# Key RMS normalisation in the second cross-attention: epsilon folded into the sum of squares, the mean step dropped, the key gain rescaled

A Trainium2 kernel in raw Bass, reviewed for correctness before it was run.

## The reference

~~~python
import numpy as np
import jax
import jax.numpy as jnp
def _softmax(x, axis=-1):
    return jax.nn.softmax(x, axis=axis)
def _gelu(x):
    return jax.nn.gelu(x, approximate=True)
def _silu(x):
    return jax.nn.silu(x)
def _sigmoid(x):
    return jax.nn.sigmoid(x)
def _layernorm(x, axis=-1, eps=1e-05):
    m = jnp.mean(x, axis=axis, keepdims=True)
    v = jnp.var(x, axis=axis, keepdims=True)
    return (x - m) / jnp.sqrt(v + eps)
def _scatter_add(tgt, idx, src, axis=0):
    return tgt.at[idx].add(src)
def _segment_sum(src, seg, n):
    return jax.ops.segment_sum(src, seg, n)
kernel_name = 'mk_flamingo_gated_d2_seqx_r8_aba2fa'
def setup_inputs(seed: int=0):
    np.random.seed(seed)
    _w = jnp.asarray
    def _rec_inputs():
        import jax
        import jax.numpy as jnp
        _rk = jax.random.key(seed)
        x = 7.22e-05 + 1 * jax.random.normal(jax.random.fold_in(_rk, 1), (4, 256, 256), jnp.float32)
        _lenS = 256 - jax.random.randint(jax.random.fold_in(_rk, 7), (4,), 0, max(1, 256 // 4) + 1, jnp.int32)
        _lenS2 = 256 - jax.random.randint(jax.random.fold_in(_rk, 8), (4,), 0, max(1, 256 // 4) + 1, jnp.int32)
        _ctx_1024P = jax.random.normal(jax.random.fold_in(_rk, 11), (4, 16, 128), jnp.float32)
        _ctx_1024c = jax.random.dirichlet(jax.random.fold_in(_rk, 511), 0.3 * jnp.ones((16,), jnp.float32), (4, 256))
        _ctx_1024t = jnp.einsum('bsk,bkd->bsd', _ctx_1024c, _ctx_1024P)
        _ctx_1024t = _ctx_1024t * jax.lax.rsqrt(jnp.mean(jnp.square(_ctx_1024t)) + 1e-12) * 0.953939
        ctx_1024 = 2.81802e-05 + 1.00001 * (_ctx_1024t + 0.3 * jax.random.normal(jax.random.fold_in(_rk, 611), (4, 256, 128), jnp.float32))
        _g = jax.random.normal(jax.random.fold_in(_rk, 9001), (2, 2), jnp.float32)
        _g = jnp.sign(_g) * jnp.maximum(jnp.abs(_g), 1.0) + (_g == 0) * 1.0
        g_xattn = _g[0]
        g_ffn = _g[1]
        return (x, ctx_1024, g_xattn, g_ffn)
    x, ctx_1024, g_xattn, g_ffn = _rec_inputs()
    def _L0_xattn_setup():
        import jax, jax.numpy as jnp
        import numpy as np
        key = jax.random.key(seed)
        ks = jax.random.split(key, 6)
        B, L, N, C, D = (8, 64, 256, 128, 128)
        return {'teacher_logits': jax.random.normal(ks[0], (B, L, N), dtype=jnp.float32), 'teacher_features': jax.random.normal(ks[1], (B, N, C), dtype=jnp.float32), 'Wq': jax.random.normal(ks[2], (D, C), dtype=jnp.float32) * (1.0 / np.sqrt(C)), 'bq': jnp.zeros((D,), dtype=jnp.float32), 'Wk': jax.random.normal(ks[3], (D, C), dtype=jnp.float32) * (1.0 / np.sqrt(C)), 'bk': jnp.zeros((D,), dtype=jnp.float32)}
    _L0_xattn_all = _L0_xattn_setup()
    _L0_xattn_in = {k: v for k, v in _L0_xattn_all.items() if k in ('Wq', 'bq', 'Wk', 'bk')}
    del _L0_xattn_all
    def _L0_ffn_setup():
        import jax, jax.numpy as jnp
        import numpy as np
        HIDDEN = 256
        INTER = 704
        EPS = 1e-05
        def rms_norm(x, g):
            var = jnp.mean(x * x, axis=-1, keepdims=True)
            return x * jax.lax.rsqrt(var + EPS) * g
        def activation_quant(x):
            scale = 127.0 / jnp.clip(jnp.max(jnp.abs(x), axis=-1, keepdims=True), 1e-05, None)
            return jnp.clip(jnp.round(x * scale), -128, 127) / scale
        def weight_quant(w):
            scale = 1.0 / jnp.clip(jnp.mean(jnp.abs(w)), 1e-05, None)
            return jnp.clip(jnp.round(w * scale), -1, 1) / scale
        def ste(x, q):
            return x + jax.lax.stop_gradient(q - x)
        def bit_linear(x, w, g):
            xn = rms_norm(x, g)
            xq = ste(xn, activation_quant(xn))
            wq = ste(w, weight_quant(w))
            return xq @ wq.T
        key = jax.random.key(seed)
        k1, k2, k3 = jax.random.split(key, 3)
        x = jax.random.normal(k1, (4, 256, HIDDEN), dtype=jnp.float32)
        gate_w = jax.random.normal(k2, (2 * INTER, HIDDEN), dtype=jnp.float32) * HIDDEN ** (-0.5)
        down_w = jax.random.normal(k3, (HIDDEN, INTER), dtype=jnp.float32) * INTER ** (-0.5)
        gate_norm_w = jnp.ones((HIDDEN,), dtype=jnp.float32)
        down_norm_w = jnp.ones((INTER,), dtype=jnp.float32)
        return {'x': x, 'gate_w': gate_w, 'down_w': down_w, 'gate_norm_w': gate_norm_w, 'down_norm_w': down_norm_w}
    _L0_ffn_all = _L0_ffn_setup()
    _L0_ffn_in = {k: v for k, v in _L0_ffn_all.items() if k in ('gate_w', 'down_w', 'gate_norm_w', 'down_norm_w')}
    del _L0_ffn_all
    def _L1_xattn_setup():
        import jax, jax.numpy as jnp
        import numpy as np
        EPS = 1e-05
        def rmsnorm(x, g, eps=EPS):
            var = jnp.mean(jnp.square(x), axis=-1, keepdims=True)
            return x * jax.lax.rsqrt(var + eps) * g
        key = jax.random.key(seed)
        ks = jax.random.split(key, 8)
        B, Sq, Skv = (2, 512, 64)
        dim, cdim, H, D = (256, 128, 16, 128)
        inner = H * D
        s = lambda f: 1.0 / np.sqrt(f)
        return {'hidden_states': jax.random.normal(ks[0], (B, Sq, dim), jnp.float32), 'encoder_hidden_states': jax.random.normal(ks[1], (B, Skv, cdim), jnp.float32), 'Wq': jax.random.normal(ks[2], (dim, inner), jnp.float32) * s(dim), 'Wk': jax.random.normal(ks[3], (cdim, inner), jnp.float32) * s(cdim), 'Wv': jax.random.normal(ks[4], (cdim, inner), jnp.float32) * s(cdim), 'Wo': jax.random.normal(ks[5], (inner, dim), jnp.float32) * s(inner), 'gq': jnp.ones((D,), jnp.float32), 'gk': jnp.ones((D,), jnp.float32)}
    _L1_xattn_all = _L1_xattn_setup()
    _L1_xattn_in = {k: v for k, v in _L1_xattn_all.items() if k in ('Wq', 'Wk', 'Wv', 'Wo', 'gq', 'gk')}
    del _L1_xattn_all
    def _L1_ffn_setup():
        import jax, jax.numpy as jnp
        import numpy as np
        H = 256
        E = 64
        I = 64
        SI = 64
        TOP_K = 8
        B, T = (2, 64)
        key = jax.random.key(seed)
        ks = jax.random.split(key, 8)
        s = 0.02
        return {'h': jax.random.normal(ks[0], (B, T, H), jnp.float32), 'gate_w': jax.random.normal(ks[1], (E, H), jnp.float32) * s, 'gu_w': jax.random.normal(ks[2], (E, 2 * I, H), jnp.float32) * s, 'dp_w': jax.random.normal(ks[3], (E, H, I), jnp.float32) * s, 'sh_gate_w': jax.random.normal(ks[4], (SI, H), jnp.float32) * s, 'sh_up_w': jax.random.normal(ks[5], (SI, H), jnp.float32) * s, 'sh_down_w': jax.random.normal(ks[6], (H, SI), jnp.float32) * s, 'sh_gate1_w': jax.random.normal(ks[7], (1, H), jnp.float32) * s}
    _L1_ffn_all = _L1_ffn_setup()
    _L1_ffn_in = {k: v for k, v in _L1_ffn_all.items() if k in ('gate_w', 'gu_w', 'dp_w', 'sh_gate_w', 'sh_up_w', 'sh_down_w', 'sh_gate1_w')}
    del _L1_ffn_all
    return {'x': x, 'ctx_1024': ctx_1024, 'g_xattn': g_xattn, 'g_ffn': g_ffn, 'L0_xattn_Wq': _L0_xattn_in['Wq'], 'L0_xattn_bq': _L0_xattn_in['bq'], 'L0_xattn_Wk': _L0_xattn_in['Wk'], 'L0_xattn_bk': _L0_xattn_in['bk'], 'L0_ffn_gate_w': _L0_ffn_in['gate_w'], 'L0_ffn_down_w': _L0_ffn_in['down_w'], 'L0_ffn_gate_norm_w': _L0_ffn_in['gate_norm_w'], 'L0_ffn_down_norm_w': _L0_ffn_in['down_norm_w'], 'L1_xattn_Wq': _L1_xattn_in['Wq'], 'L1_xattn_Wk': _L1_xattn_in['Wk'], 'L1_xattn_Wv': _L1_xattn_in['Wv'], 'L1_xattn_Wo': _L1_xattn_in['Wo'], 'L1_xattn_gq': _L1_xattn_in['gq'], 'L1_xattn_gk': _L1_xattn_in['gk'], 'L1_ffn_gate_w': _L1_ffn_in['gate_w'], 'L1_ffn_gu_w': _L1_ffn_in['gu_w'], 'L1_ffn_dp_w': _L1_ffn_in['dp_w'], 'L1_ffn_sh_gate_w': _L1_ffn_in['sh_gate_w'], 'L1_ffn_sh_up_w': _L1_ffn_in['sh_up_w'], 'L1_ffn_sh_down_w': _L1_ffn_in['sh_down_w'], 'L1_ffn_sh_gate1_w': _L1_ffn_in['sh_gate1_w']}
def reference(x, ctx_1024, g_xattn, g_ffn, L0_xattn_Wq, L0_xattn_bq, L0_xattn_Wk, L0_xattn_bk, L0_ffn_gate_w, L0_ffn_down_w, L0_ffn_gate_norm_w, L0_ffn_down_norm_w, L1_xattn_Wq, L1_xattn_Wk, L1_xattn_Wv, L1_xattn_Wo, L1_xattn_gq, L1_xattn_gk, L1_ffn_gate_w, L1_ffn_gu_w, L1_ffn_dp_w, L1_ffn_sh_gate_w, L1_ffn_sh_up_w, L1_ffn_sh_down_w, L1_ffn_sh_gate1_w):
    import jax
    import jax.numpy as jnp
    def _L0_xattn_ref(teacher_logits, teacher_features, Wq, bq, Wk, bk):
        import jax, jax.numpy as jnp
        import numpy as np
        query = jnp.einsum('bnc,dc->bnd', teacher_features, Wq) + bq
        key = jnp.einsum('bnc,dc->bnd', teacher_features, Wk) + bk
        energy = jnp.einsum('bnd,bmd->bnm', query, key)
        attention = jax.nn.softmax(energy, axis=-1)
        x_m = jnp.einsum('bln,bmn->blm', teacher_logits, attention)
        return x_m
    def _L0_ffn_ref(x, gate_w, down_w, gate_norm_w, down_norm_w):
        import jax, jax.numpy as jnp
        import numpy as np
        HIDDEN = 256
        INTER = 704
        EPS = 1e-05
        def rms_norm(x, g):
            var = jnp.mean(x * x, axis=-1, keepdims=True)
            return x * jax.lax.rsqrt(var + EPS) * g
        def activation_quant(x):
            scale = 127.0 / jnp.clip(jnp.max(jnp.abs(x), axis=-1, keepdims=True), 1e-05, None)
            return jnp.clip(jnp.round(x * scale), -128, 127) / scale
        def weight_quant(w):
            scale = 1.0 / jnp.clip(jnp.mean(jnp.abs(w)), 1e-05, None)
            return jnp.clip(jnp.round(w * scale), -1, 1) / scale
        def ste(x, q):
            return x + jax.lax.stop_gradient(q - x)
        def bit_linear(x, w, g):
            xn = rms_norm(x, g)
            xq = ste(xn, activation_quant(xn))
            wq = ste(w, weight_quant(w))
            return xq @ wq.T
        y = bit_linear(x, gate_w, gate_norm_w)
        gate, up = jnp.split(y, 2, axis=-1)
        h = gate * jax.nn.sigmoid(gate) * up
        return bit_linear(h, down_w, down_norm_w)
    def _L1_xattn_ref(hidden_states, encoder_hidden_states, Wq, Wk, Wv, Wo, gq, gk):
        import jax, jax.numpy as jnp
        import numpy as np
        EPS = 1e-05
        def rmsnorm(x, g, eps=EPS):
            var = jnp.mean(jnp.square(x), axis=-1, keepdims=True)
            return x * jax.lax.rsqrt(var + eps) * g
        B, Sq, _ = hidden_states.shape
        Skv = encoder_hidden_states.shape[1]
        D = gq.shape[0]
        H = Wq.shape[1] // D
        scale = 1.0 / np.sqrt(D)
        q = (hidden_states @ Wq).reshape(B, Sq, H, D)
        k = (encoder_hidden_states @ Wk).reshape(B, Skv, H, D)
        v = (encoder_hidden_states @ Wv).reshape(B, Skv, H, D)
        q = rmsnorm(q, gq)
        k = rmsnorm(k, gk)
        scores = jnp.einsum('bqhd,bkhd->bhqk', q, k) * scale
        attn = jax.nn.softmax(scores, axis=-1)
        out = jnp.einsum('bhqk,bkhd->bqhd', attn, v)
        out = out.reshape(B, Sq, H * D)
        return out @ Wo
    def _L1_ffn_ref(h, gate_w, gu_w, dp_w, sh_gate_w, sh_up_w, sh_down_w, sh_gate1_w):
        import jax, jax.numpy as jnp
        import numpy as np
        H = 256
        E = 64
        I = 64
        SI = 64
        TOP_K = 8
        B, T = (2, 64)
        Bb, Tt, Hh = h.shape
        x = h.reshape(Bb * Tt, Hh)
        N = x.shape[0]
        logits = x @ gate_w.T
        topv, topi = jax.lax.top_k(logits, TOP_K)
        rw = jax.nn.softmax(topv.astype(jnp.float32), axis=-1).astype(x.dtype)
        W = jnp.zeros((N, E), x.dtype).at[jnp.arange(N)[:, None], topi].set(rw)
        gu = jnp.einsum('nh,eih->nei', x, gu_w)
        gate, up = (gu[..., :I], gu[..., I:])
        inter = jax.nn.silu(gate) * up
        inter_w = inter * W[:, :, None]
        out = jnp.einsum('nei,ehi->nh', inter_w, dp_w)
        sh_inter = jax.nn.silu(x @ sh_gate_w.T) * (x @ sh_up_w.T)
        sh_out = sh_inter @ sh_down_w.T
        sh_g = jax.nn.sigmoid(x @ sh_gate1_w.T)
        out = out + sh_g * sh_out
        return out.reshape(Bb, Tt, Hh)
    x = x + jnp.tanh(g_xattn[0]) * _L0_xattn_ref(_layernorm(x, axis=-1), ctx_1024, L0_xattn_Wq, L0_xattn_bq, L0_xattn_Wk, L0_xattn_bk)
    x = x + jnp.tanh(g_ffn[0]) * _L0_ffn_ref(_layernorm(x, axis=-1), L0_ffn_gate_w, L0_ffn_down_w, L0_ffn_gate_norm_w, L0_ffn_down_norm_w)
    x = x + jnp.tanh(g_xattn[1]) * _L1_xattn_ref(_layernorm(x, axis=-1), ctx_1024, L1_xattn_Wq, L1_xattn_Wk, L1_xattn_Wv, L1_xattn_Wo, L1_xattn_gq, L1_xattn_gk)
    x = x + jnp.tanh(g_ffn[1]) * _L1_ffn_ref(_layernorm(x, axis=-1), L1_ffn_gate_w, L1_ffn_gu_w, L1_ffn_dp_w, L1_ffn_sh_gate_w, L1_ffn_sh_up_w, L1_ffn_sh_down_w, L1_ffn_sh_gate1_w)
    return x
_drawn_inputs = setup_inputs
def setup_inputs(seed=0):
    import zlib
    import numpy as np
    out = dict(_drawn_inputs(seed))
    spreads = {'g_ffn': (-1.0, 0.6),
     'L0_xattn_bq': (0.0, 0.1),
     'L0_xattn_bk': (0.0, 0.8),
     'L0_ffn_gate_norm_w': (1.0, 0.2),
     'L0_ffn_down_norm_w': (1.0, 0.2),
     'L1_xattn_gq': (1.0, 0.592),
     'L1_xattn_gk': (1.0, 0.6)}
    factors = {'L1_ffn_gate_w': 8.0,
     'L1_ffn_gu_w': 8.0,
     'L1_ffn_dp_w': 8.0,
     'L1_ffn_sh_gate_w': 8.0,
     'L1_ffn_sh_up_w': 8.0,
     'L1_ffn_sh_down_w': 8.0,
     'L1_ffn_sh_gate1_w': 8.0}
    for name, (base, spread) in spreads.items():
        noise = np.random.default_rng([zlib.crc32(name.encode()), seed]).standard_normal(out[name].shape)
        drawn = base * np.exp(spread * noise) if base else spread * noise
        out[name] = jnp.asarray(drawn.astype(out[name].dtype))
    for name, factor in factors.items():
        out[name] = (out[name] * factor).astype(out[name].dtype)
    return out
~~~

## The kernel before

This version passed the check below.

Parts that the change does not touch are left out, as marked.

~~~python
from contextlib import ExitStack
import concourse.bass as bass
from concourse import mybir
F32 = mybir.dt.float32
F32R = mybir.dt.float32r
BF16 = mybir.dt.bfloat16
I16 = mybir.dt.int16
ALU = mybir.AluOpType
ACT = mybir.ActivationFunctionType
AX = mybir.AxisListType
P = 128
BATCH, SEQ, HID, CDIM = 4, 256, 256, 128
TOK = BATCH * SEQ
TILES = TOK // P
KH = HID // P
INTER = 704
HALF = INTER // 2
KI = 6
TAIL = INTER - 5 * P
HEADS, D = 16, 128
PAIRS = HEADS // 2
GROUPS = PAIRS * BATCH
EXPERTS, TOPK, EI = 64, 8, 64
EPAIRS = EXPERTS // 2
LOGC = 66
EPS = 1e-5
MAGIC = 12582912.0
CODE = 16384.0
LOWEST = -3.0e38
EARLY = 5
AHEAD = 6
SPLIT = 2
LAST = 28
GAIN = 127.0 / EPS
def flamingo_kernel(nc, x_tok, ctx_tok, ctxT, qk0, bias0, gains, gate_wT, down_wT, down_tail,
                    norm_g1, norm_g2, gqk, head_qk, head_vo, router_w, expert_w, shared_w,
                    shared_down, outT, w_rows):
    with ExitStack() as ctx:
        def sb(name, shape, dt=F32):
            return ctx.enter_context(nc.sbuf_tensor(name, shape, dt))
        def sem(name):
            return ctx.enter_context(nc.semaphore(name))
        pairs = [ctx.enter_context(nc.psum_tensor(f"bank{2 * i}", [P, 2, 512], F32)) for i in range(4)]
# ... lines 44 to 49 left out
        ones_r = sb("ones_r", [P, P], F32R)
        minus_half = sb("minus_half", [P, 8])
        minus_magic = sb("minus_magic", [P, 1])
        minus_code = sb("minus_code", [P, 1])
# ... lines 54 to 81 left out
        amax2 = sb("amax2", [P, TILES])
        gqk_raw = sb("gqk_raw", [P, 2])
        gk = sb("gk", [P, 1])
        ssq = sb("ssq", [P, 2, 8])
        msq = sb("msq", [P, 8])
        rk = sb("rk", [P, 4])
        rq = sb("rq", [P, 4, 4])
        rowmax = sb("rowmax", [P, 2, 2, 2])
# ... lines 90 to 144 left out
        def sf(name, shape, dt=F32):
            return bctx.enter_context(nc.sbuf_tensor(name, shape, dt))
# ... lines 147 to 164 left out
        PIECES = (slice(0, SEQ), slice(SEQ, 2 * SEQ), slice(2 * SEQ, 4 * SEQ))
# ... lines 166 to 177 left out
        def sc(name, shape, dt=F32):
            return cctx.enter_context(nc.sbuf_tensor(name, shape, dt))
# ... lines 180 to 183 left out
        att = sc("att", [P, 2, 2, 2, SEQ])
        k_sq = sc("k_sq", [P, 2, 2, D])
        m_all = sc("m_all", [P, PAIRS, 2, 2, HID], F32R)
        attT_hi = sc("attT_hi", [P, 2, 2, SEQ], F32R)
# ... lines 188 to 193 left out
        ectx.enter_context(nc.sbuf_tensor("ahead_of_m", [P, 8704], F32))
        m_whole = ectx.enter_context(nc.sbuf_tensor("m_whole", [P, PAIRS, 2, 2, HID], F32))
# ... lines 196 to 200 left out
        a_exp, a_Thi, a_rawQ, a_sqQ, a_rawK, a_sqK, a_hiQ, a_hiK, a_Ohi, a_Mhi, a_Whi = (sem(n) for n in (
            "a_exp", "a_Thi", "a_rawQ", "a_sqQ", "a_rawK", "a_sqK", "a_hiQ", "a_hiK", "a_Ohi", "a_Mhi", "a_Whi"))
        v_max, v_shift_c, v_Tlo, v_Y, v_inv, v_Qlo, v_Klo, v_sqK, v_mk, v_mq, v_Olo, v_Mlo, v_gk = (
            sem(n) for n in ("v_max", "v_shift_c", "v_Tlo", "v_Y", "v_inv", "v_Qlo", "v_Klo", "v_sqK", "v_mk",
                             "v_mq", "v_Olo", "v_Mlo", "v_gk"))
        g_rk, g_rq, g_kn, g_att, v_Wlo, g_Wlo = (sem(n) for n in ("g_rk", "g_rq", "g_kn", "g_att", "v_Wlo", "g_Wlo"))
        dctx = ExitStack()
        def sd(name, shape, dt=F32):
            return dctx.enter_context(nc.sbuf_tensor(name, shape, dt))
# ... lines 210 to 229 left out
        GB, UB = 6, 7
        ACC = [[0, 4], [1, 5]]
        SBK, TBK, OBK, YBK, QBK, KBK = [0, 1], [2, 3], 4, 5, 6, 7
# ... lines 233 to 242 left out
        def w_hi(p):
            return front_hi[:, p, :] if p < EARLY else back_hi[:, p - EARLY, :]
        def w_lo(p):
            return front_lo[:, p, :] if p < EARLY else back_lo[:, p - EARLY, :]
        def vo_raw(p):
            return w_keep[:, :, :].rearrange("p a n -> p (a n)")[:, 0:768] if p % 2 else wvo_raw[:, :]
        e_hi, e_lo = front_hi, front_lo
        def e_raw(r):
            return raw[:, r, :] if r < 2 else (wvo_raw, e_more)[r - 2][:, :]
        block = ctx.enter_context(nc.Block())
        def split_mm(pe, out, l_hi, l_lo, r_hi_, r_lo_, start, stop):
# ... lines 254 to 257 left out
        def _(sp):
# ... lines 259 to 272 left out
            sp.dma_start(g2[:, :], norm_g2.partition_broadcast(P)).then_inc(l_g2, 16)
            sp.dma_start(gqk_raw[:, :], gqk).then_inc(l_gqk, 16)
            sp.dma_start(r_raw[:, :, :], router_w).then_inc(l_routed, 16)
            sp.dma_start(s_raw[:, :, :, :], shared_w).then_inc(l_routed, 16)
# ... lines 277 to 348 left out
            def second_half(e, r):
                sp.wait_ge(v_Elo, e + (EPAIRS - 5))
                load_expert(r, e)
                sp.wait_ge(v_mul2, e + (EPAIRS - 3 if isinstance(e, int) and e < 4 else EPAIRS - 1))
                spread_rows(r, e, 1)
            for e in range(16):
                second_half(e, e % 4)
                if e < 12:
                    move_x(2 * e % 4, 1 + e // 2)
                    move_x(2 * e % 4 + 1, 1 + e // 2)
                else:
                    move_x(e % 4, 7)
            with sp.Fori(4, EPAIRS // 4 - 1) as i:
# ... lines 362 to 373 left out
        def _(pool):
            pool.memset(ones[:, :], 1.0).then_inc(pool_const, 1)
            pool.memset(ident[:, :], 0.0).then_inc(pool_const, 1)
            pool.memset(minus_half[:, :], -0.5).then_inc(pool_const, 1)
            pool.memset(minus_magic[:, :], -MAGIC).then_inc(pool_const, 1)
            pool.wait_ge(pool_const, 4)
            pool.affine_select(out=ident[:, :], in_=ident[:, :], compare_op=ALU.not_equal, fill=1.0, base=0,
                               pattern=[[-1, P]], channel_multiplier=1).then_inc(pool_const, 1)
            def power(asked, k, src, dst, n, done):
                pool.wait_ge(asked, k + 1)
                pool.tensor_tensor(dst, src, minus_half[:, 0:n], ALU.pow).then_inc(done, 1)
            def both_w(p):
                pool.wait_ge(l_hqk[p % 2], (p // 2) * 16 + 16)
                link_g(pool, pool.tensor_scalar(w_hi(p), raw[:, p % 2, :], 1.0, 0.0, ALU.mult, ALU.add))
                pool.tensor_tensor(w_lo(p), raw[:, p % 2, :], f(w_hi(p)), ALU.subtract).then_inc(g_Wlo, 1)
            def low_w(p, piece):
# ... lines 390 to 393 left out
            def root_0(b):
                c = slice(2 * b, 2 * b + 2)
                pool.wait_ge(v_pw1, b + 1)
                pool.tensor_scalar(negm[:, c], mv[:, c, 0], -1.0, 0.0, ALU.mult, ALU.add)
                pool.tensor_scalar(vare[:, c], mv[:, c, 1], 1.0, EPS, ALU.mult, ALU.add).then_inc(g_va0, 1)
            def power_0(b):
                c = slice(2 * b, 2 * b + 2)
                pool.wait_ge(g_va0, b + 1)
                pool.tensor_tensor(rstd[:, c], vare[:, c], minus_half[:, 0:2], ALU.pow).then_inc(g_pw1, 1)
            def root_1(b):
                c = slice(2 * b, 2 * b + 2)
                pool.wait_ge(v_pw2, b + 1)
                pool.tensor_scalar(tinyB[:, 0, c], mv[:, c, 1], 1.0 + EPS, EPS * EPS, ALU.mult,
                                   ALU.add).then_inc(g_pw2, 1)
            def power_1(b):
                c = slice(2 * b, 2 * b + 2)
                pool.wait_ge(g_pw2, 2 * b + 1)
                pool.tensor_tensor(tinyB[:, 1, c], tinyB[:, 0, c], minus_half[:, 0:2], ALU.pow).then_inc(g_pw2, 1)
            def root_2(b):
                c = slice(2 * b, 2 * b + 2)
                pool.wait_ge(a_h1, 2 * b + 2)
                pool.tensor_scalar(tinyB[:, 5, c], sumh[:, c], 1.0 / INTER, EPS, ALU.mult, ALU.add).then_inc(g_pw3, 1)
            def power_2(b):
                c = slice(2 * b, 2 * b + 2)
                pool.wait_ge(g_pw3, 2 * b + 1)
                pool.tensor_tensor(tinyB[:, 6, c], tinyB[:, 5, c], minus_half[:, 0:2], ALU.pow).then_inc(g_pw3, 1)
            def root_3(b):
                c = slice(2 * b, 2 * b + 2)
                pool.wait_ge(v_pw1, b + BATCH + 1)
                pool.tensor_scalar(negm[:, c], mv[:, c, 0], -1.0, 0.0, ALU.mult, ALU.add)
                pool.tensor_scalar(vare[:, c], mv[:, c, 1], 1.0, EPS, ALU.mult, ALU.add).then_inc(g_va0, 1)
            def power_3(b):
                c = slice(2 * b, 2 * b + 2)
                pool.wait_ge(g_va0, b + BATCH + 1)
                pool.tensor_tensor(rstd[:, c], vare[:, c], minus_half[:, 0:2], ALU.pow).then_inc(g_pw1, 1)
            def scale_gain(gain, loaded):
                pool.wait_ge(loaded, 16)
                pool.tensor_scalar(gain[:, :], gain[:, :], GAIN, 0.0, ALU.mult, ALU.add).then_inc(g_gain, 1)
            def scale_back_1(b):
                c = slice(2 * b, 2 * b + 2)
                pool.wait_ge(v_sc1, b + 1)
                if b == 0:
                    pool.wait_ge(v_abs, 1)
                    pool.tensor_scalar(wsk[:, 0:1], wsc[:, 0:1], 1.0 / (127.0 * GAIN), 0.0, ALU.mult, ALU.add)
                pool.tensor_tensor(tinyB[:, 8, c], tinyB[:, 3, c], tinyB[:, 1, c], ALU.mult).then_inc(g_sc1, 1)
            def limit_1(b):
                c = slice(2 * b, 2 * b + 2)
                pool.wait_ge(g_sc1, 2 * b + 1)
                pool.tensor_scalar(tinyB[:, 4, c], tinyB[:, 8, c], 127.0, wsk[:, 0:1], ALU.max,
                                   ALU.mult).then_inc(g_sc1, 1)
            def scale_back_2(b):
                c = slice(2 * b, 2 * b + 2)
                pool.wait_ge(v_sc2, 2 * b + 2)
                if b == 0:
                    pool.wait_ge(v_abs, 3)
                    pool.wait_ge(a_tg, 1)
                    pool.tensor_scalar(wsk[:, 1:2], wsc[:, 1:2], 1.0 / (127.0 * GAIN), tg[:, 2:3], ALU.mult, ALU.mult)
                pool.tensor_tensor(tinyB[:, 9, c], amax2[:, c], tinyB[:, 6, c], ALU.mult).then_inc(g_sc2, 1)
            def limit_2(b):
                c = slice(2 * b, 2 * b + 2)
                pool.wait_ge(g_sc2, 2 * b + 1)
                pool.tensor_scalar(tinyB[:, 7, c], tinyB[:, 9, c], 127.0, wsk[:, 1:2], ALU.max,
                                   ALU.mult).then_inc(g_sc2, 1)
            def normalise_0(i):
                pool.wait_ge(g_pw1, i // 2 + 1)
                pool.tensor_scalar(u[:, i, :], x[:, i, :], negm[:, i:i + 1], rstd[:, i:i + 1], ALU.add,
                                   ALU.mult).then_inc(g_u0, 1)
            def normalise_1(i):
                pool.wait_ge(g_pw1, i // 2 + BATCH + 1)
                pool.tensor_scalar(u[:, i, :], x[:, i, :], negm[:, i:i + 1], rstd[:, i:i + 1], ALU.add,
                                   ALU.mult).then_inc(g_u1, 1)
            def round_gate(k):
                pool.wait_ge(v_abs, 2)
                pool.tensor_scalar(gate_raw[:, k, :], gate_raw[:, k, :], wsi[:, 0:1], MAGIC, ALU.mult,
                                   ALU.add).then_inc(g_gr, 1)
            def times_gain(i):
                pool.wait_ge(v_h1, i + 1)
                if i == 0:
                    pool.wait_ge(g_gain, 2)
                pool.tensor_tensor(w2[:, i, :], h_raw[:, i % 2, :], g2[:, :], ALU.mult).then_inc(g_w2, 1)
            def rms_k(n):
                pool.wait_ge(v_mk, n + 1)
                wait(pool, g_kn, n)
                pool.tensor_tensor(rk[:, :], msq[:, 4:8], minus_half[:, 0:4], ALU.pow).then_inc(g_rk, 1)
            def times_rk(n):
                pool.wait_ge(g_rk, n + 1)
                k = k_raw[:, n % 2, :, :, :].rearrange("p t h d -> p (t h) d")
                pool.tensor_tensor(k, k, rk[:, :].unsqueeze(2).broadcast_to([P, 4, D]),
                                   ALU.mult).then_inc(g_kn, 1)
            def rms_q(n):
                wait(pool, a_exp, n * 4 - 12)
                pool.wait_ge(v_mq, n + 1)
                pool.tensor_tensor(rq[:, n % 4, :], msq[:, 0:4], minus_half[:, 0:4], ALU.pow).then_inc(g_rq, 1)
            def normalise_att(n, h):
                pool.wait_ge(v_inv, n * 2 + h + 1)
                a = att[:, n % 2, h, :, :]
                pool.tensor_tensor(a, a, rowinv[:, n % 2, h, :].unsqueeze(2).broadcast_to([P, 2, SEQ]),
                                   ALU.mult).then_inc(g_att, 1)
            pool.wait_ge(pool_const, 5)
            pool.memset(down_raw[TAIL:P, 5, :], 0.0).then_inc(pool_const, 1)
            pool.wait_ge(pool_const, 6)
            pool.memset(minus_code[:, :], -CODE).then_inc(pool_const, 1)
            pool.wait_ge(pool_const, 7)
            pool.tensor_copy(ident_16[:, :], ident[:, :]).then_inc(pool_const, 1)
            def low_ctxT():
                pool.wait_ge(a_ctx, 1)
                pool.tensor_tensor(ctxT_lo[:, :], ctxT_raw[:, :], f(ctxT_hi[:, :]), ALU.subtract).then_inc(g_ctx, 1)
            def low_ctx():
                pool.wait_ge(a_ctx, 2)
                pool.tensor_tensor(ctx_lo[:, :, :], ctx_raw[:, :, :], f(ctx_hi[:, :, :]), ALU.subtract).then_inc(g_ctx, 1)
            low_ctxT()
            root_0(0)
            power_0(0)
            normalise_0(0)
            normalise_0(1)
            root_0(1)
            power_0(1)
            normalise_0(2)
            normalise_0(3)
            root_0(2)
            power_0(2)
            normalise_0(4)
            normalise_0(5)
            scale_gain(g1, l_g1)
            root_0(3)
            power_0(3)
# ... lines 520 to 630 left out
            def shared_gate(half):
                pool.wait_ge(a_wexp, 2 * half + 2)
                wait(pool, t_wk, half)
                link_g(pool, pool.tensor_scalar(shg[:, :], shg[:, :], 0.5, 0.5, ALU.mult, ALU.add))
                link_g(pool, pool.tensor_scalar(shcat[:, :, 0].bitcast(F32R), shg[:, :], 1.0, 0.0, ALU.mult, ALU.add))
                pool.tensor_tensor(shcat[:, :, 1].bitcast(F32R), shg[:, :], shcat[:, :, 0],
                                   ALU.subtract).then_inc(g_sg, 1)
            for g in range(AHEAD, GROUPS):
# ... lines 639 to 644 left out
                if g + 1 < GROUPS and g != 28:
                    for h in range(2 if g + 1 < LAST else 1):
                        normalise_att(g + 1, h)
                if n - 1 < GROUPS:
# ... lines 649 to 685 left out
        def _(pe):
# ... lines 687 to 768 left out
            def turn_q2(i, bk):
                pe.wait_ge(v_r2, i + 1)
                for k in range(KI):
                    n = P if k < 5 else TAIL
                    mm = pe.transpose(bank_16(bk)[0:n, k * P:(k + 1) * P], code(w2[:, i, k * P:k * P + n]),
                                      ident_16[:, :])
                mm.then_inc(t_q2, 1)
            def down(i, bk2):
                pe.wait_ge(a_q2, i + 1)
                for k in range(KI):
                    n = P if k < 5 else TAIL
                    mm = pe.matmul(bank[bk2][:, HID:2 * HID], hT[0:n, i % 2, k, :], down_t[0:n, k, :],
                                   start=k == 0, stop=k == KI - 1)
# ... lines 782 to 785 left out
            def proj_q(n, bk=QBK, fresh=False):
                b, p = n // PAIRS, n % PAIRS
                if b == 0:
                    pe.wait_ge(*((v_Wlo, p + 1) if p < EARLY else (g_Wlo, 3 * (p - EARLY) + 1)))
                if p == 0:
                    pe.wait_ge(c_u, 1 + b)
# ... lines 792 to 799 left out
            def proj_k(n, bk=KBK, fresh=False):
                b, p = n // PAIRS, n % PAIRS
                if b == 0:
                    pe.wait_ge(*((v_Wlo, p + 1) if p < EARLY else (g_Wlo, 3 * (p - EARLY) + 1)))
                if not fresh:
                    wait(pe, a_rawK, n)
# ... lines 806 to 833 left out
            def turn(g, h):
                if g < LAST:
                    pe.wait_ge(g_att, g * 2 + h + 1)
                elif h == 0:
                    pe.wait_ge(g_att, LAST + g + 1)
                else:
                    pe.wait_ge(a_att, (g - LAST) * 2 + 2)
                wait(pe, v_Tlo, g * 2 - 1 + h)
# ... lines 842 to 1280 left out
        def _(act):
# ... lines 1282 to 1306 left out
            def square_k(n, bk):
                act.wait_ge(a_rawK, n + 1)
                for c in range(4):
                    sq = bank[bk][:, c * D:(c + 1) * D]
                    act.activation(sq, sq, ACT.Square,
                                   accum_out=ssq[:, n % 2, 4 + c:5 + c]).then_inc(a_sqK, 1)
            def copy_q1(i, bk):
                act.wait_ge(t_q1, i + 1)
# ... lines 1315 to 1320 left out
            def silu_0(i):
# ... lines 1322 to 1326 left out
                act.activation(silu_g[:, i % 2, :].rearrange("p (c n) -> p c n", c=2), pairs[0][:, :, 0:HALF],
                               ACT.Silu, scale=tinyB[:, 4, i:i + 1]).then_inc(a_s1, 1)
            def square_h(i):
                act.wait_ge(v_h1, i + 1)
# ... lines 1331 to 1342 left out
            def square_q(n, bk=QBK):
                act.wait_ge(a_rawQ, n + 1)
                wait(act, v_mq, n - 1)
                for c in range(4):
                    sq = bank[bk][:, c * D:(c + 1) * D]
                    act.activation(sq, sq, ACT.Square,
                                   accum_out=ssq[:, n % 2, c:c + 1]).then_inc(a_sqQ, 1)
            def raw_k(n, bk=KBK):
                act.wait_ge(t_K, n + 1)
# ... lines 1352 to 1358 left out
            def high_k(n, bk=KBK):
# ... lines 1360 to 1362 left out
                wait(act, t_S, n * 2 - 2)
                act.activation(kh[:, :, n % 2, :], bank4(bk), ACT.Copy, scale=gk[:, 0:1]).then_inc(a_hiK, 1)
            def high_att(g, h):
                act.wait_ge(t_T, g * 2 + h + 1)
# ... lines 1367 to 1372 left out
            def exps(n, h):
                act.wait_ge(v_shift_c, n + 1)
                wait(act, t_T, n * 2 - 2)
                for t in range(2):
                    act.activation(att[:, n % 2, h, t, :], bank4(SBK[h])[:, t, :], ACT.Exp,
                                   bias=shift[:, n % 2, h, t:t + 1], scale=rq[:, n % 4, t * 2 + h:t * 2 + h + 1],
                                   accum_out=rowsum[:, n % 2, h, t:t + 1]).then_inc(a_exp, 1)
            def normalise_att(n):
                act.wait_ge(v_inv, n * 2 + 2)
                for t in range(2):
                    a = att[:, n % 2, 1, t, :]
                    act.activation(a, a, ACT.Copy, scale=rowinv[:, n % 2, 1, t:t + 1]).then_inc(a_att, 1)
            def high_m(p, bk=KBK):
                act.wait_ge(t_M, p + 1)
                if p == 0:
                    act.wait_ge(a_tg, 1)
                if p >= PAIRS - 2:
                    act.wait_ge(a_h1, p + 1)
                act.activation(m_hi[:, p, :, :], bank4(bk), ACT.Copy, scale=tg[:, 1:2]).then_inc(a_Mhi, 1)
            def whole_m(p, bk):
                act.wait_ge(t_M, p + 1)
                act.activation(m_raw[:, p, :, :], bank4(bk), ACT.Copy, scale=tg[:, 1:2]).then_inc(a_Mhi, 1)
            def weight_exps(half):
                act.wait_ge(v_shift, half + 1)
                act.activation(wexp[:, :, :], shifted[:, :, :], ACT.Exp).then_inc(a_wexp, 1)
                act.activation(shg[:, :], logits[:, :, EXPERTS], ACT.Tanh, scale=0.5).then_inc(a_wexp, 1)
            def keep_rows(half, bk):
                act.wait_ge(t_wk, half + 1)
# ... lines 1401 to 1670 left out
            for q in range(2, 24):
                if q == 17:
# ... lines 1673 to 1677 left out
                    split_e(q + 2)
                else:
                    step(q, q % 2, q, q, (q + 2) // 4)
                if q in (8, 11):
# ... lines 1682 to 1695 left out
            for e in range(4):
                q, s = EPAIRS + e, EPAIRS + 2 + e
                silu(e % 2, s, q)
                if e < 2:
                    act.wait_ge(t_F, 2 * e + 2)
                else:
                    act.wait_ge(t_D, q - 1)
                high_inter(e % 2, s)
# ... lines 1704 to 1708 left out
            for r in range(3):
                q = 2 * EPAIRS - 4 + r
                if r < 2:
                    step(r, r % 2, q + 2, q, (q + 2) // 4)
                else:
                    last_steps(r % 2, q + 2, q)
            def last_silu(half, bk, s):
# ... lines 1716 to 1729 left out
        def _(dve):
            T = tinyB
# ... lines 1732 to 1746 left out
            def ask_rstd(i0, i1, asked):
                dve.tensor_scalar(vare[:, i0:i1], mv[:, i0:i1, 1], EPS, None, ALU.add).then_inc(asked, 1)
            def normalise(i0, i1):
                for i in range(i0, i1):
# ... lines 1751 to 1775 left out
            def add_A(b, bk):
# ... lines 1777 to 1779 left out
                xb = x[:, 2 * b:2 * b + 2, :]
                dve.scalar_tensor_tensor(xb, bank4(bk), tg[:, 0:1], xb, ALU.mult, ALU.add).then_inc(v_xA, 1)
            def stats_1(b):
                dve.wait_ge(v_xA, b + 1)
# ... lines 1784 to 1807 left out
            def round_1(i):
                dve.wait_ge(v_sc1, i // 2 + 1)
                dve.tensor_scalar(w1[:, i, :], w1[:, i, :], T[:, 2, i:i + 1], MAGIC + CODE, ALU.mult,
                                  ALU.add).then_inc(v_r1, 1)
            def weight_scale(i, bk, n):
                dve.wait_ge(t_abs, i + 1)
                dve.tensor_scalar(wsc[:, i:i + 1], bank[bk][:, 0:1], 1.0 / n, EPS, ALU.mult,
                                  ALU.max).then_inc(v_abs, 1)
            def inv_scale(i):
                dve.wait_ge(v_abs, 2 * i + 1)
                dve.reciprocal(wsi[:, i:i + 1], wsc[:, i:i + 1]).then_inc(v_abs, 1)
            def round_down():
                dve.wait_ge(v_abs, 4)
                dve.tensor_scalar(down_raw[:, :, :], down_raw[:, :, :], wsi[:, 1:2], MAGIC, ALU.mult,
                                  ALU.add).then_inc(v_dr, 1)
            def low_w(p):
                dve.wait_ge(a_Whi, p + 1)
                dve.tensor_tensor(w_lo(p), raw[:, p % 2, :], f(w_hi(p)), ALU.subtract).then_inc(v_Wlo, 1)
            def times_up_0(i):
                dve.wait_ge(a_s1, i + 1)
                dve.wait_ge(t_z1, i + 1)
                wait(dve, a_h1, i - 1)
                wait(dve, g_w2, i - 1)
                dve.scalar_tensor_tensor(h_raw[:, i % 2, :].rearrange("p (c n) -> p c n", c=2),
                                         pairs[1][:, :, 0:HALF], T[:, 4, i:i + 1],
                                         silu_g[:, i % 2, :].rearrange("p (c n) -> p c n", c=2), ALU.mult,
                                         ALU.mult).then_inc(v_h1, 1)
            def absmax_2(i):
                dve.wait_ge(g_w2, i + 1)
                dve.tensor_reduce(amax2[:, i:i + 1], w2[:, i, :], AX.X, ALU.max,
                                  apply_absolute_value=True).then_inc(v_amax, 1)
            def inv_max_2(b):
                c = slice(2 * b, 2 * b + 2)
                dve.wait_ge(v_amax, 2 * b + 2)
                dve.reciprocal(T[:, 11, c], amax2[:, c]).then_inc(v_sc2, 1)
            def scales_2(b):
                c = slice(2 * b, 2 * b + 2)
                dve.wait_ge(v_sc2, 2 * b + 1)
                dve.wait_ge(g_pw3, 2 * b + 2)
                dve.scalar_tensor_tensor(sc2[:, c], T[:, 11, c], 127.0, T[:, 6, c], ALU.mult,
                                         ALU.min).then_inc(v_sc2, 1)
            def round_2(i):
                dve.wait_ge(v_sc2, i // 2 * 2 + 2)
                dve.tensor_scalar(w2[:, i, :], w2[:, i, :], sc2[:, i:i + 1], MAGIC + CODE, ALU.mult,
                                  ALU.add).then_inc(v_r2, 1)
            def add_down(i, bk2):
                dve.wait_ge(t_y2, i + 1)
                dve.wait_ge(g_sc2, i // 2 * 2 + 2)
                dve.scalar_tensor_tensor(x[:, i, :], bank[bk2][:, HID:2 * HID], T[:, 7, i:i + 1], x[:, i, :],
                                         ALU.mult, ALU.add).then_inc(v_xB, 1)
            def stats_2(i):
                dve.wait_ge(v_xB, i + 1)
                token_stats(i, i + 1, v_st0)
            def aggr_2(i):
                dve.wait_ge(v_st0, i + BATCH + 1)
                ins = token_mean(i, i + 1)
                if i % 2:
                    ins.then_inc(v_pw1, 1)
            def first_mean_k(n):
                dve.wait_ge(a_sqK, n * 4 + 4)
                wait(dve, g_rk, n)
                dve.tensor_scalar(msq[:, 4:8], ssq[:, n % 2, 4:8], 1.0 / D, EPS, ALU.mult, ALU.add).then_inc(v_mk, 1)
            def low_q(n, bk=QBK):
                dve.wait_ge(a_hiQ, n + 1)
                dve.tensor_tensor(ql[:, :, n % 2, :], bank4(bk), f(qh[:, :, n % 2, :]),
                                  ALU.subtract).then_inc(v_Qlo, 1)
            def low_k(n, bk=KBK):
                dve.wait_ge(a_hiK, n + 1)
                dve.scalar_tensor_tensor(kl[:, :, n % 2, :], bank4(bk), gk[:, 0:1], f(kh[:, :, n % 2, :]), ALU.mult,
                                         ALU.subtract).then_inc(v_Klo, 1)
            def mean_k(n):
                dve.wait_ge(a_rawK, n + 1)
                wait(dve, v_sqK, n * 4 - 8)
                wait(dve, v_mk, n - 1)
                for c in range(4):
                    k = k_raw[:, n % 2, c // 2, c % 2, :]
                    dve.tensor_tensor_reduce(out=k_sq[:, c // 2, c % 2, :], in0=k, in1=k, scale=1.0, scalar=0.0,
                                             op0=ALU.mult, op1=ALU.add,
                                             accum_out=ssq[:, n % 2, 4 + c:5 + c]).then_inc(v_sqK, 1)
                wait(dve, g_rk, n)
                dve.wait_ge(v_sqK, n * 4 - 4)
                dve.tensor_scalar(msq[:, 4:8], ssq[:, n % 2, 4:8], 1.0 / D, EPS, ALU.mult, ALU.add).then_inc(v_mk, 1)
            def mean_q(n):
                dve.wait_ge(a_sqQ, n * 4 + 4)
                wait(dve, g_rq, n)
                dve.tensor_scalar(msq[:, 0:4], ssq[:, n % 2, 0:4], 1.0 / D, EPS, ALU.mult, ALU.add).then_inc(v_mq, 1)
            def row_max(n, h):
                dve.wait_ge(t_S, n * 2 + h + 1)
                wait(dve, a_exp, n * 4 - 4)
                dve.tensor_reduce(rowmax[:, n % 2, h, :], bank4(SBK[h]), AX.X, ALU.max,
                                  negate=True).then_inc(v_max, 1)
            def row_shift(n):
                dve.wait_ge(v_max, n * 2 + 2)
                dve.wait_ge(g_rq, n + 1)
                dve.tensor_tensor(shift[:, n % 2, :, :], rowmax[:, n % 2, :, :],
                                  rq[:, n % 4, :].rearrange("p (t h) -> p h t", t=2), ALU.mult).then_inc(v_shift_c, 1)
            def low_att(g, h):
                dve.wait_ge(a_Thi, g * 2 + h + 1)
                dve.tensor_tensor(attT_lo[:, h, :, :], bank4(TBK[h]), f(attT_hi[:, h, :, :]),
                                  ALU.subtract).then_inc(v_Tlo, 1)
            def row_inverse(n, h):
                dve.wait_ge(a_exp, n * 4 + 2 * h + 2)
                dve.reciprocal(rowinv[:, n % 2, h, :], rowsum[:, n % 2, h, :]).then_inc(v_inv, 1)
            def add_output(b):
                dve.wait_ge(t_Y, 16 * b + 16)
                xb = x[:, 2 * b:2 * b + 2, :]
                dve.tensor_tensor(xb, bank4(YBK), xb, ALU.add).then_inc(v_Y, 1)
            def low_o(g):
                dve.wait_ge(a_Ohi, g + 1)
                dve.tensor_tensor(o_lo[:, :, :], bank4(OBK), f(o_hi[:, :, :]), ALU.subtract).then_inc(v_Olo, 1)
            def low_m(p, bk=KBK):
                dve.wait_ge(a_Mhi, p + 1)
                dve.scalar_tensor_tensor(m_lo[:, p, :, :], bank4(bk), tg[:, 1:2], f(m_hi[:, p, :, :]), ALU.mult,
                                         ALU.subtract).then_inc(v_Mlo, 1)
            def take_logits(half, j, bk):
                dve.wait_ge(t_log, half * 2 + j + 1)
                wait(dve, t_wk, half)
                wait(dve, a_wexp, 2 * half)
                link(dve, dve.tensor_copy(logits[:, 2 * j:2 * j + 2, :], bank4(bk)[:, :, 0:LOGC]))
                dve.tensor_tensor(logits[:, 2 * j:2 * j + 2, :], bank4(bk)[:, :, LOGC:2 * LOGC],
                                  logits[:, 2 * j:2 * j + 2, :], ALU.add).then_inc(v_log, 1)
            def best_eight(half):
                dve.wait_ge(v_log, half * 2 + 2)
                for i in range(4):
# ... lines 1932 to 1944 left out
            def sum_weights(half):
                dve.wait_ge(a_wexp, 2 * half + 2)
                link(dve, dve.tensor_tensor(chosen[:, :, :], chosen[:, :, :], wexp[:, :, :], ALU.mult))
                link(dve, dve.tensor_reduce(wsum[:, :], chosen[:, :, :], AX.X, ALU.add))
                dve.reciprocal(winv[:, :], wsum[:, :]).then_inc(v_wt, 1)
            def weights():
# ... lines 1951 to 1953 left out
            def low_e(q):
                dve.wait_ge(a_Ehi, q + 1)
                dve.tensor_tensor(e_lo[:, q % 4, :], e_raw(q % 4), f(e_hi[:, q % 4, :]),
                                  ALU.subtract).then_inc(v_Elo, 1)
            def split_m(p):
                dve.wait_ge(a_Mhi, p + 1)
                link(dve, dve.tensor_scalar(m_hi[:, p, :, :], m_raw[:, p, :, :], 1.0, 0.0, ALU.mult, ALU.add))
                dve.tensor_tensor(m_lo[:, p, :, :], m_raw[:, p, :, :], f(m_hi[:, p, :, :]),
                                  ALU.subtract).then_inc(v_Mlo, 1)
            def times_up(slot, s, q):
                dve.wait_ge(a_silu, s + 1)
                dve.wait_ge(t_U, q + 1)
                dve.tensor_tensor(prod[:, slot, :], gate_s[:, slot, :], bank[UB][:, :],
                                  ALU.mult).then_inc(v_mul1, 1)
            def shared_times_up(slot, s, bk):
                dve.wait_ge(a_silu, s + 1)
                dve.tensor_tensor(prod[EI:P, slot, :], gate_s[EI:P, slot, :], bank[bk][EI:P, :],
                                  ALU.mult).then_inc(v_mul1, 1)
            def times_shared(slot, s, t):
                dve.wait_ge(v_mul1, s + 1)
                dve.wait_ge(t_W, t + 1)
                dve.wait_ge(a_Ihi, s - 1)
                dve.tensor_tensor(inter[EI:P, slot, :], prod[EI:P, slot, :], bank[2 + t][EI:P, :],
                                  ALU.mult).then_inc(v_mul2, 1)
            def low_shared(slot, s):
                dve.wait_ge(a_Ihi, s + 1)
                dve.tensor_tensor(inter_hi[0:EI, slot, :], inter[EI:P, slot, :], f(inter_hi[EI:P, slot, :]),
                                  ALU.subtract).then_inc(v_Ilo, 1)
            def times_loaded(slot, s, par, turn):
                dve.wait_ge(v_mul1, s + 1)
                dve.wait_ge(l_wall[par], turn * 32 + 32)
                wait(dve, a_Ihi, s - 1)
                dve.tensor_tensor(inter[:, slot, :], prod[:, slot, :], w_all[:, par, :], ALU.mult).then_inc(v_mul2, 1)
            def low_inter(slot, s):
                dve.wait_ge(a_Ihi, s + 1)
                dve.tensor_tensor(inter_lo[:, slot, :], inter[:, slot, :], f(inter_hi[:, slot, :]),
                                  ALU.subtract).then_inc(v_Ilo, 1)
            def round_ones():
                dve.wait_ge(pool_const, 5)
                dve.tensor_copy(ones_r[:, :], ones[:, :])
            def key_gain():
                dve.wait_ge(l_gqk, 16)
                dve.tensor_scalar(gk[:, :], gqk_raw[:, 0:1], gqk_raw[:, 1:2], float(D) ** -0.5, ALU.mult,
                                  ALU.mult).then_inc(v_gk, 1)
            stats_0(0)
            aggr_0(0)
            stats_0(1)
            max_A(0, 2)
            max_A(1, 6)
            aggr_0(1)
            inv_A(0)
            max_A(2, 0)
            norm_A(0)
            inv_A(1)
            stats_0(2)
            aggr_0(2)
            stats_0(3)
            norm_A(1)
            aggr_0(3)
            inv_A(2)
            max_A(3, 3)
            add_A(0, 1)
            norm_A(2)
            weight_scale(0, 0, 2 * INTER * HID)
            inv_scale(0)
            stats_1(0)
            aggr_1(0)
            times_g1(0)
            times_g1(1)
            add_A(1, 0)
            absmax_1(0)
            stats_1(1)
            weight_scale(1, 5, INTER * HID)
            inv_max_1(0)
            aggr_1(1)
            scales_1(0)
            inv_scale(1)
            times_g1(2)
            times_g1(3)
            round_1(0)
            inv_A(3)
            round_1(1)
            norm_A(3)
            absmax_1(1)
            low_w(0)
# ... lines 2039 to 2296 left out
            def finish(t):
                for hb in range(2):
                    dve.wait_ge(t_F, 4 * t + hb + 1)
                    dve.scalar_tensor_tensor(final[:, hb, t, :], bank[ACC[hb][t]][:, :], tg[:, 3:4],
                                             xT_end[:, hb, t * 512:(t + 1) * 512], ALU.mult, ALU.add).then_inc(v_out, 1)
            for q in range(2, 24):
                products(q, q % 2, q, q, q // 4)
# ... lines 2304 to 2351 left out
            for r in range(3):
                q = 2 * EPAIRS - 4 + r
                if r < 2:
                    step(r, r % 2, q + 2, q, q + 2, q // 4)
                else:
                    last_steps(r, r % 2, q + 2, q, q // 4)
            def last_loaded(half, s):
# ... lines 2359 to 2380 left out
def kernel(**inputs):
# ... lines 2382 to 2421 left out
    aps = [nc.dram_tensor(f"in_{k}", v.shape, mybir.dt.from_np(v.dtype), kind="ExternalInput").ap()
           for k, v in arrays.items()]
    out = nc.dram_tensor("outT", (KH, P, TOK), F32, kind="ExternalOutput").ap()
    w_rows = nc.dram_tensor("w_rows", (EXPERTS, TOK), F32, kind="Internal").ap()
# ... lines 2426 to 2430 left out
~~~

## The change

The change takes one VectorE instruction per head pair and batch out of the key normalisation, except in the first two trips. The reduction over the squared keys now starts from `D * EPS`, so GpSimd can raise its accumulator directly to the power -0.5 without a separate scale-and-add into `msq`. The first two trips, whose squares come from ScalarE, use the same unscaled form. The constant factor sqrt(D) that leaves `rk` is absorbed in the key gain `gk`, which is computed once.

~~~diff
--- before.py
+++ after.py
@@ -471,11 +471,15 @@
                 if i == 0:
                     pool.wait_ge(g_gain, 2)
                 pool.tensor_tensor(w2[:, i, :], h_raw[:, i % 2, :], g2[:, :], ALU.mult).then_inc(g_w2, 1)
             def rms_k(n):
-                pool.wait_ge(v_mk, n + 1)
+                if n < 2:
+                    pool.wait_ge(v_mk, n + 1)
+                else:
+                    pool.wait_ge(v_sqK, n * 4 - 4)
                 wait(pool, g_kn, n)
-                pool.tensor_tensor(rk[:, :], msq[:, 4:8], minus_half[:, 0:4], ALU.pow).then_inc(g_rk, 1)
+                sums = msq[:, 4:8] if n < 2 else ssq[:, n % 2, 4:8]
+                pool.tensor_tensor(rk[:, :], sums, minus_half[:, 0:4], ALU.pow).then_inc(g_rk, 1)
             def times_rk(n):
                 pool.wait_ge(g_rk, n + 1)
                 k = k_raw[:, n % 2, :, :, :].rearrange("p t h d -> p (t h) d")
                 pool.tensor_tensor(k, k, rk[:, :].unsqueeze(2).broadcast_to([P, 4, D]),
@@ -1865,9 +1869,9 @@
                     ins.then_inc(v_pw1, 1)
             def first_mean_k(n):
                 dve.wait_ge(a_sqK, n * 4 + 4)
                 wait(dve, g_rk, n)
-                dve.tensor_scalar(msq[:, 4:8], ssq[:, n % 2, 4:8], 1.0 / D, EPS, ALU.mult, ALU.add).then_inc(v_mk, 1)
+                dve.tensor_scalar(msq[:, 4:8], ssq[:, n % 2, 4:8], 1.0, D * EPS, ALU.mult, ALU.add).then_inc(v_mk, 1)
             def low_q(n, bk=QBK):
                 dve.wait_ge(a_hiQ, n + 1)
                 dve.tensor_tensor(ql[:, :, n % 2, :], bank4(bk), f(qh[:, :, n % 2, :]),
                                   ALU.subtract).then_inc(v_Qlo, 1)
@@ -1877,17 +1881,14 @@
                                          ALU.subtract).then_inc(v_Klo, 1)
             def mean_k(n):
                 dve.wait_ge(a_rawK, n + 1)
                 wait(dve, v_sqK, n * 4 - 8)
-                wait(dve, v_mk, n - 1)
+                wait(dve, g_rk, n - 1)
                 for c in range(4):
                     k = k_raw[:, n % 2, c // 2, c % 2, :]
-                    dve.tensor_tensor_reduce(out=k_sq[:, c // 2, c % 2, :], in0=k, in1=k, scale=1.0, scalar=0.0,
+                    dve.tensor_tensor_reduce(out=k_sq[:, c // 2, c % 2, :], in0=k, in1=k, scale=1.0, scalar=D * EPS,
                                              op0=ALU.mult, op1=ALU.add,
                                              accum_out=ssq[:, n % 2, 4 + c:5 + c]).then_inc(v_sqK, 1)
-                wait(dve, g_rk, n)
-                dve.wait_ge(v_sqK, n * 4 - 4)
-                dve.tensor_scalar(msq[:, 4:8], ssq[:, n % 2, 4:8], 1.0 / D, EPS, ALU.mult, ALU.add).then_inc(v_mk, 1)
             def mean_q(n):
                 dve.wait_ge(a_sqQ, n * 4 + 4)
                 wait(dve, g_rq, n)
                 dve.tensor_scalar(msq[:, 0:4], ssq[:, n % 2, 0:4], 1.0 / D, EPS, ALU.mult, ALU.add).then_inc(v_mq, 1)
@@ -1992,9 +1993,9 @@
                 dve.wait_ge(pool_const, 5)
                 dve.tensor_copy(ones_r[:, :], ones[:, :])
             def key_gain():
                 dve.wait_ge(l_gqk, 16)
-                dve.tensor_scalar(gk[:, :], gqk_raw[:, 0:1], gqk_raw[:, 1:2], float(D) ** -0.5, ALU.mult,
+                dve.tensor_scalar(gk[:, :], gqk_raw[:, 0:1], gqk_raw[:, 1:2], float(D) ** 0.5, ALU.mult,
                                   ALU.mult).then_inc(v_gk, 1)
             stats_0(0)
             aggr_0(0)
             stats_0(1)
~~~

## The check

The check is the build for the chip, then a run in the instruction-level simulator with its race detector on. The run must end, and the outputs must be finite and agree with the reference within bounds. The ways it can end:

A. it passes
B. a data race: two accesses to the same memory (SBUF, PSUM or DRAM) that nothing orders, a PSUM bank conflict among them
C. a semaphore race: a wait that different increments can meet, or an increment or clear that is not ordered with a wait and can change what the wait sees
D. deadlock or hang: instructions wait on each other for ever, whether the build finds the cycle, the simulator stops, or the run times out
E. NaN or inf turns up in an output or on the way
F. wrong values: finite, but they differ from the reference by more than the check allows
G. a read of memory that was never written or still holds another tile's data, or an access out of bounds
H. the build refuses the kernel: no space, an operand or instruction that the hardware rules do not allow, or a check of the builder such as low-precision accumulation
I. the chip stops the program with an error

## The review, before the run

**Semaphore counts.** `mean_k` serves n >= 2 and raises `v_sqK` four times per call. After `mean_k(n)` the count is 4(n-1), which is what `pool.wait_ge(v_sqK, n * 4 - 4)` asks: 4 at n = 2, 8 at n = 3. `first_mean_k` raises `v_mk` to 1 and then 2, and `rms_k` waits on `v_mk` only for n < 2. No visible wait needs `v_mk` above 2. The rest of `raw_k` is not shown, and a wait there on `v_mk` would hang; its natural guard is the transpose of the older keys.

**`ssq[:, n % 2, 4:8]`.** VectorE writes it in `mean_k(n)` and GpSimd now reads it in `rms_k(n)`. The next writer is `mean_k(n + 2)`, whose `wait(dve, g_rk, n - 1)` becomes `g_rk >= n + 1`. That count means `rms_k(n)` has finished. At n = 2 the wait is `g_rk >= 1`, so `rms_k(0)` is done. It followed `first_mean_k(0)`, which itself followed ScalarE's four `a_sqK` increments. At n = 3 the same chain holds with 2. `square_q` writes columns 0:4, which are disjoint.

**`k_raw`.** `times_rk(n)` overwrites the keys in place after `g_rk >= n + 1`. `rms_k(n)` waited for all four reductions of `mean_k(n)`, so their reads are complete.

**`k_sq`, `rk`, `msq`.**
- `wait(dve, v_sqK, n * 4 - 8)` still orders the rewrites of `k_sq`.
- `wait(pool, g_kn, n)` still guards `rk`.
- `msq[:, 4:8]` is now used only for n = 0 and 1, guarded by `g_rk` and `v_mk`.

**Progress.** `mean_k(n)` formerly waited for `g_rk >= n` midway and now needs only n - 1. The new order is looser than one that ran, so no cycle appears in the visible code.

**Shapes and build rules.** `ssq[:, n % 2, 4:8]` is [P, 4], as `msq[:, 4:8]` was. All operands are fp32 in SBUF, and the reduction seed is an immediate. Nothing new should be refused.

**Numerics.** This is where the change deserves the least trust. The old factor was rk_old = (s/D + EPS)^-0.5. The new one is rk_new = (s + D·EPS)^-0.5 = rk_old / sqrt(D). Both paths agree on this: `1.0, D * EPS` for n < 2 and `scalar=D * EPS` after.

The old gain was gq·gk·D^-0.5, which carries the reference's `scale = 1.0 / np.sqrt(D)`. To keep rk·gain unchanged, the gain must grow by sqrt(D), giving D^-0.5 · D^0.5 = 1. The code instead writes `float(D) ** 0.5`. The product becomes gq·gk·rk_old, without the 1/sqrt(D), so the scores are sqrt(128) = 11.3 times too large.

Nothing shown compensates. `high_k` and `low_k` both use the same `gk`, so high and low parts stay consistent with each other but share the wrong scale. `mean_q` still divides by D and adds EPS, so `rq` is unchanged. The input `gqk` and the host code are untouched, and the earlier version passed with D^-0.5.

The softmax is not invariant to such a factor. With lognormal gains of spread about 0.6, the mean of (gq·gk)² is about 4, so correct scores spread by roughly 2. They would now spread by over 20, and each row becomes nearly one-hot. The attention output then moves by an amount of order its own size, is weighted by tanh of a gate of magnitude at least 1, and feeds the top-8 routing. No rounding bound covers that.

The result stays finite. `row_max` and `row_shift` subtract the maximum of the same enlarged scores with the same `rq`, so the largest exponent is about 0 and the row sum is about 1 or more. Seed semantics of the reduction hardly matter: 0.00128 is small against a sum of 128 squares.

Chances: A 2%, B 2%, C 1%, D 2%, E 1%, F 90%, G 1%, H 1%, I 0%.

Forecast: F

## The result

The version gave wrong values.

~~~text
output 0 (4, 256, 256): relative error 6.399e-01 (under 2e-2 is asked for); farthest at (2, 65, 39): 29.620010375976562 for 4.2967448234558105
~~~

## The repair

A later version passed the same check. Against the failing version:

~~~diff
--- before.py
+++ after.py
@@ -1988,19 +1988,19 @@
             def low_inter(slot, s):
                 dve.wait_ge(a_Ihi, s + 1)
                 dve.tensor_tensor(inter_lo[:, slot, :], inter[:, slot, :], f(inter_hi[:, slot, :]),
                                   ALU.subtract).then_inc(v_Ilo, 1)
             def round_ones():
                 dve.wait_ge(pool_const, 5)
                 dve.tensor_copy(ones_r[:, :], ones[:, :])
             def key_gain():
                 dve.wait_ge(l_gqk, 16)
-                dve.tensor_scalar(gk[:, :], gqk_raw[:, 0:1], gqk_raw[:, 1:2], float(D) ** 0.5, ALU.mult,
+                dve.tensor_scalar(gk[:, :], gqk_raw[:, 0:1], gqk_raw[:, 1:2], 1.0, ALU.mult,
                                   ALU.mult).then_inc(v_gk, 1)
             stats_0(0)
             aggr_0(0)
             stats_0(1)
             max_A(0, 2)
             max_A(1, 6)
             aggr_0(1)
             inv_A(0)
             max_A(2, 0)
~~~

## Why

The fault is one constant in `key_gain`: `float(D) ** 0.5`, where the rest of the change needs 1.

Let s be the sum of the 128 squared key elements of one head. Before the change, `msq` held s/D + EPS, and `rms_k` raised it to the power -0.5. After the change the input of that power is s + D·EPS. For n < 2 it comes from `1.0, D * EPS` in `first_mean_k`, and for later n from the reduction with `scalar=D * EPS`. This sum is D times the old value, so `rk` is smaller by sqrt(D) on both paths.

The old gain was gq·gk·D^-0.5, and its last factor is the reference's `scale = 1.0 / np.sqrt(D)`. To keep the product of `rk` and gain, the gain must grow by sqrt(D). That gives gq·gk·D^-0.5·D^0.5 = gq·gk. The code instead multiplies by D^0.5 itself. It replaced the old factor with the compensation where the two had to be multiplied. The gain is therefore D^0.5 = 11.3 times too large, and so is every score of the second cross-attention.

Nothing later cancels the factor. `high_k` and `low_k` both take `gk[:, 0:1]`, so the high and low parts agree with each other and carry the same wrong scale. `mean_q` still divides by D, so `rq` is unchanged. `row_max` and `row_shift` work on the same enlarged scores, so the exponentials stay bounded and the result is finite. The softmax is far too sharp, and the error enters `x` before the expert layer, where it can also change the routing. The tool reports relative error 6.399e-01 where under 2e-2 is asked for, and an element at (2, 65, 39) with 29.62 for 4.2967.

The repair changes only that operand, from `float(D) ** 0.5` to `1.0`. It is a cure: the gain now matches the unscaled `rk`, and the check is unchanged. The later version passed.

Everything else in the original change stays in the passing version, so none of it is at fault by itself. This includes:
- the new wait `pool.wait_ge(v_sqK, n * 4 - 4)` in `rms_k`;
- the wait `wait(dve, g_rk, n - 1)` in `mean_k`;
- the direct read of `ssq[:, n % 2, 4:8]`;
- the removed scale-and-add;
- the reduction seed.

The evidence leaves two things open. How much of the 0.64 comes from the attention itself and how much from changed routing is not measured. The passing run also hardly tests whether the seed is added exactly once: D·EPS is 0.00128 against a sum estimated at about 128, a relative shift of about 1e-5, far below the bound. Restoring the old scale-and-add and its waits together with the old gain would also remove the fault, since that version passed, but it would give up the saved instruction.

## On a chip

The fault would do the same harm on a chip: the wrong constant is an ordinary operand of the VectorE instruction, so the scores would be 11.3 times too large and the outputs finite but wrong, with nothing in the code to raise an error. This rests on the code; no chip run is shown.

## The review in hindsight

The review forecast F and named the cause. The deciding step was to write old and new factor as one product: "rk_new = (s + D·EPS)^-0.5 = rk_old / sqrt(D)", then "the gain must grow by sqrt(D), giving D^-0.5 · D^0.5 = 1". The repair writes exactly that 1.0.

It also checked that both key paths, n < 2 and later, use the same unscaled form, and that `mean_q` and `gqk` gave no compensation. That closed the possibility that the factor was made good elsewhere.

Its open worry, a wait on `v_mk` in the unshown part of `raw_k`, did not come true: the repaired version keeps the same semaphores and passed. Its estimate that scores would spread by over 20 explains why the error is far beyond rounding, but no run shows that number.

## What to carry to other kernels

When a change moves a constant factor from one step to another, write the whole product before and after and compare, including factors that already sat in the receiving step. Here the gain already held D^-0.5, so absorbing sqrt(D) had to give 1, and D^0.5 on its own left the scores 11.3 times too large. Check every path that produces the rescaled value, since one constant must serve them all. Here the softmax was shifted by the maximum of the same wrong scores, so the outputs stayed finite and the run raised no error: such a fault has to be found by working out the product or by comparing values with the reference.
